# A change to a kernel

A Trainium2 kernel in raw Bass. Each change is traced through the code before it is run; then its result is given, and at the end why.

## The inputs

From the reference program:

~~~python
kernel_name = 'mk_seq_preln_d1_jaxref_r8_09df77'
_drawn_inputs = setup_inputs
def setup_inputs(seed: int=0):
    np.random.seed(seed)
    _w = jnp.asarray
    def _L0_attn_setup():
        import jax, jax.numpy as jnp
        import numpy as np
        HIDDEN = 512
        HEADS = 32
        D_K = HIDDEN // HEADS
        key = jax.random.key(seed)
        ks = jax.random.split(key, 5)
        scale = 1.0 / np.sqrt(HIDDEN)
        x = jax.random.normal(ks[0], (2, 256, HIDDEN), dtype=jnp.float32)
        w_q = jax.random.uniform(ks[1], (HIDDEN, HIDDEN), jnp.float32, -scale, scale)
        w_k = jax.random.uniform(ks[2], (HIDDEN, HIDDEN), jnp.float32, -scale, scale)
        w_v = jax.random.uniform(ks[3], (HIDDEN, HIDDEN), jnp.float32, -scale, scale)
        w_o = jax.random.uniform(ks[4], (HIDDEN, HIDDEN), jnp.float32, -scale, scale)
        return {'x': x, 'w_q': w_q, 'w_k': w_k, 'w_v': w_v, 'w_o': w_o}
    _L0_attn_in = _L0_attn_setup()
    def _L0_ffn_setup():
        import jax, jax.numpy as jnp
        import numpy as np
        import math
        SQRT7 = math.sqrt(7.0)
        EPS = 1e-05
        def int4_quant(x):
            beta = jnp.mean(jnp.abs(x), axis=-1, keepdims=True)
            x_q = jnp.clip(jnp.round(x * SQRT7 / (beta + EPS)), -8, 7)
            return x_q * (beta * SQRT7) / SQRT7
        def int8_quant(x):
            gamma = jnp.max(jnp.abs(x), axis=-1, keepdims=True)
            x_q = jnp.clip(jnp.round(x * 127.0 / (gamma + EPS)), -128, 127)
            return x_q * gamma / 127.0
        def bitlinear(x, w, scale):
            w_mean = jnp.mean(jnp.abs(w))
            w_q = jnp.clip(jnp.round(w / (w_mean + EPS)), -1.0, 1.0)
            w_eff = w_q * w_mean * scale
            return jnp.einsum('...i,oi->...o', x, w_eff)
        key = jax.random.key(seed)
        ks = jax.random.split(key, 4)
        H, I = (512, 1376)
        B, S = (2, 256)
        x = jax.random.normal(ks[0], (B, S, H), dtype=jnp.float32)
        w_gate = jax.random.uniform(ks[1], (I, H), jnp.float32, -1.0, 1.0) / np.sqrt(H)
        w_up = jax.random.uniform(ks[2], (I, H), jnp.float32, -1.0, 1.0) / np.sqrt(H)
        w_down = jax.random.uniform(ks[3], (H, I), jnp.float32, -1.0, 1.0) / np.sqrt(I)
        ones = jnp.ones((1,), jnp.float32)
        return {'x': x, 'w_gate': w_gate, 'w_up': w_up, 'w_down': w_down, 's_gate': ones, 's_up': ones, 's_down': ones}
    _L0_ffn_in = _L0_ffn_setup()
    _d = {'L0_attn_x': _L0_attn_in['x'], 'L0_attn_w_q': _L0_attn_in['w_q'], 'L0_attn_w_k': _L0_attn_in['w_k'], 'L0_attn_w_v': _L0_attn_in['w_v'], 'L0_attn_w_o': _L0_attn_in['w_o'], 'L0_ffn_w_gate': _L0_ffn_in['w_gate'], 'L0_ffn_w_up': _L0_ffn_in['w_up'], 'L0_ffn_w_down': _L0_ffn_in['w_down'], 'L0_ffn_s_gate': _L0_ffn_in['s_gate'], 'L0_ffn_s_up': _L0_ffn_in['s_up'], 'L0_ffn_s_down': _L0_ffn_in['s_down']}
    _x0 = _d['L0_attn_x']
    _d['L0_attn_x'] = jax.random.normal(jax.random.fold_in(jax.random.key(seed), 1), (2, 1024, 512), dtype=_x0.dtype)
    del _x0
    return _d
def setup_inputs(seed=0):
    import zlib
    import numpy as np
    out = dict(_drawn_inputs(seed))
    spreads = {}
    factors = {}
    for name, (base, spread) in spreads.items():
        noise = np.random.default_rng([zlib.crc32(name.encode()), seed]).standard_normal(out[name].shape)
        drawn = base * np.exp(spread * noise) if base else spread * noise
        out[name] = jnp.asarray(drawn.astype(out[name].dtype))
    for name, factor in factors.items():
        out[name] = (out[name] * factor).astype(out[name].dtype)
    return out
~~~

## The kernel

This version passes the check below. Parts that the changes do not touch are left out, as marked.

~~~python
from contextlib import ExitStack
import numpy as np
import concourse.bass as bass
from concourse import mybir
ALU = mybir.AluOpType
ACT = mybir.ActivationFunctionType
AX = mybir.AxisListType
F32 = mybir.dt.float32
BF16 = mybir.dt.bfloat16
FP16 = mybir.dt.float16
I32 = mybir.dt.int32
P = 128
BATCH, SEQ, HID = 2, 1024, 512
HEADS, DK = 32, 16
INTER = 1376
LN_EPS = 1e-5
Q_EPS = 1e-5
SQRT7 = float(np.sqrt(7.0))
MAGIC = 12582912.0
TOK = BATCH * SEQ
TILES = TOK // P
BT = SEQ // P
KT = HID // P
SH = P // DK
SUPERS = BATCH * HEADS // SH
SPB = HEADS // SH
GH = 4
HALF = 512
KEYT = SEQ // P
STEPS = 4 * KEYT
EARLY_TRANSPOSES = {8: 8, 10: 12}
AHEAD = 16
SIDE = 64
PAIRS = SH // 2
ROWS = 3 * DK
AUG = ROWS + 2
AUX_HIGH, AUX_LOW = 32768.0, 8.0
HALF_RANGE = 32768.0
EXPONENT = 0x7F800000
IT = (INTER + P - 1) // P
ILAST = INTER - (IT - 1) * P
MEAN_BANK = (3, 3, 7)
JOBS = 4 * SUPERS
UNITS = 4 * SUPERS
# ... lines 45 to 51 stand in the diff
CHAIN = (1, 0, 2)
NORM_BANK = (7, 6, 3)
CH = INTER // 4
WCOL = KT * INTER
DCOL = IT * HID
def build(nc, x, wqT, wkT, wvT, woT, wgT, wuT, wdT, s_gate, s_up, s_down, out):
    ctx = ExitStack()
    with ctx:
        def sb(name, shape, dt):
            return ctx.enter_context(nc.sbuf_tensor(name, shape, dt))
        def sem(name):
            return ctx.enter_context(nc.semaphore(name))
        parts_d = nc.dram_tensor("parts_d", [SUPERS, 2, SH, 2, DK, SEQ], FP16, kind="Internal").ap()
        att_d = nc.dram_tensor("att_d", [BATCH, 2 * DK, SH, SPB, SEQ], F32, kind="Internal").ap()
        rden_d = nc.dram_tensor("rden_d", [BATCH, SH, SPB, SEQ], F32, kind="Internal").ap()
        XV = sb("XV", [P, 4, 4096], F32)
        QK = sb("QK", [P, 2, PAIRS, 2, SEQ], FP16)
        PB = sb("PB", [P, 3, GH, HALF], F32)
        spl = sb("spl", [P, 2, 3, HALF], FP16)
        qk32 = sb("qk32", [P, 2, HALF], F32)
        Vg = sb("Vg", [P, 2, KEYT, GH, 32], F32)
        wqk = sb("wqk", [P, 2, 2, KT, HID], FP16)
        wo = sb("wo", [P, KT, HID], F32)
        OS = sb("OS", [P, 2, HALF], F32)
        tg = sb("tg", [P, KT, INTER], BF16)
        tu = sb("tu", [P, KT, INTER], BF16)
        td = sb("td", [P, IT, HID], BF16)
        ident = sb("ident", [P, P], F32)
        identb = sb("identb", [P, P], BF16)
        identh = sb("identh", [P, P], FP16)
        ones = sb("ones", [P, P], F32)
        expo = sb("expo", [P, 4], F32)
# ... lines 84 to 90 left out
        nmb = sb("nmb", [P, 4, 2, 2, 2], FP16)
        nmT = sb("nmT", [2 * GH, 2, HALF], FP16)
# ... lines 93 to 112 left out
        def xin(t):
            return XV[:, 3, t % 4 * HID:(t % 4 + 1) * HID] if 4 <= t < 8 else PB[:, 0, t % 4]
        xnr = PB[:, 1]
# ... lines 116 to 121 left out
        DQ = DCOL // 4
# ... lines 123 to 130 left out
            return tern[w][:, q * n:(q + 1) * n]
        num = [XV[:, 1, :].rearrange("p (g t) -> p g t", g=SPB), XV[:, 2, :].rearrange("p (g t) -> p g t", g=SPB)]
        rdn = QK[:, :, :, :, :].rearrange("p s q h t -> p (s q h t)").bitcast(F32).rearrange(
            "p (b g t) -> p b g t", b=BATCH, g=SPB)
        den = qk32[:, :, 0:256]
        xh = XV[:, 0, 0:1024].rearrange("p (s n) -> p s n", s=2)
        att = XV[:, 0, 1024:2048].rearrange("p (s g t) -> p s g t", s=2, g=SPB)
        junk = XV[:, 0, 2048:2560]
        hin = XV[:, 3, 0:2 * INTER].rearrange("p (s n) -> p s n", s=2)
        rel = XV[:, 3, 2 * INTER:2 * INTER + 2 * CH].rearrange("p (s n) -> p s n", s=2)
        xr = PB[:, 0]
        outt = PB[:, 1, 0:2]
        vgb = Vg[:, :, :, :, :].rearrange("p s k h d -> p (s k h d)").bitcast(BF16)
        xq = vgb[:, 0:1024].rearrange("p (s n) -> p s n", s=2)
        xqT = vgb[:, 1024:2048].rearrange("p (s k t) -> p s k t", s=2, k=KT)
        qi = spl[:, :, :, :].rearrange("p s a n -> p (s a n)").bitcast(BF16)[:, 0:2 * INTER].rearrange("p (s n) -> p s n", s=2)
        qiT = PB[:, 2].rearrange("p h n -> p (h n)").bitcast(BF16)[:, 0:2 * IT * P].rearrange(
            "p (s k t) -> p s k t", s=2, k=IT)
        wraw = [t[:, :, :].rearrange("p k n -> p (k n)").bitcast(F32)[:, 0:KT * HID].rearrange("p (k n) -> p k n", k=KT)
                for t in (td, tu)] + [wo[:, :, :]]
        wv = PB[:, 2].rearrange("p h n -> p (h n)").bitcast(FP16).rearrange("p (a k n) -> p a k n", a=2, k=KT)
        wpart = [wqk[:, 0], wqk[:, 1], wv]
        xparts = [XV[:, b, :].bitcast(FP16).rearrange("p (a k t) -> p a k t", a=2, k=KT) for b in range(BATCH)]
        crow = OS[0:1, :, :].bitcast(FP16).rearrange("p r n -> p (r n)").rearrange("p (r n) -> p r n", r=2)
        ps = ctx.enter_context(nc.psum_tensor("ps", [P, 8, 512], F32))
        x_in = [sem(f"x_in{r}") for r in range(8)]
        s_in, wo_in = sem("s_in"), sem("wo_in")
        raw_in = [sem(f"raw_in{w}") for w in range(3)]
        consts, ident_ok, id_zero = sem("consts"), sem("ident_ok"), sem("id_zero")
        bn_step, stats, var_ok, rs_ready = sem("bn_step"), sem("stats"), sem("var_ok"), sem("rs_ready")
        xn_ready, xt_psum, xt_copy = sem("xn_ready"), sem("xt_psum"), sem("xt_copy")
        v_psum, v_copy = sem("v_psum"), sem("v_copy")
# ... lines 163 to 168 stand in the diff
        aux_set, aux_in = sem("aux_set"), sem("aux_in")
        wn_in, wn_sum, wn_psum, wn_tot = [sem(f"wn_in{w}") for w in range(3)], sem("wn_sum"), sem("wn_psum"), sem("wn_tot")
        wn_pow, wn_step, wn_scale, es_ready = sem("wn_pow"), sem("wn_step"), sem("wn_scale"), sem("es_ready")
        w_high, w_low, xl_ready, v_back = sem("w_high"), sem("w_low"), sem("xl_ready"), sem("v_back")
        vg_ready, vg_ones = sem("vg_ready"), sem("vg_ones")
        s_psum, s_used = sem("s_psum"), sem("s_used")
        nm_ready, nm_step, nm_parts = sem("nm_ready"), sem("nm_step"), sem("nm_parts")
        rows_psum, rows_used = sem("rows_psum"), sem("rows_used")
        nm_in = [sem(f"nm_in{r}") for r in range(2)]
        st_psum, probs, av_done = sem("st_psum"), sem("probs"), sem("av_done")
        os_copy, os_out = sem("os_copy"), [sem(f"os_out{r}") for r in range(2)]
        den_in = [sem(f"den_in{b}") for b in range(2)]
        num_in = [sem(f"num_in{b}") for b in range(2)]
        rdn_in = [sem(f"rdn_in{b}") for b in range(2)]
        den_rec, rden_out = sem("den_rec"), sem("rden_out")
        xr_in = [sem(f"xr_in{r}") for r in range(4)]
        att_ready, o_psum, x2_ready, f_stats = sem("att_ready"), sem("o_psum"), sem("x2_ready"), sem("f_stats")
        f_bn, f_var, f_rs, xh_ready, x_abs = sem("f_bn"), sem("f_var"), sem("f_rs"), sem("xh_ready"), sem("x_abs")
        q_step, xq_ready, xq_psum, xq_copy = sem("q_step"), sem("xq_ready"), sem("xq_psum"), sem("xq_copy")
        g_psum, u_psum, rel_ready, sq_ready = sem("g_psum"), sem("u_psum"), sem("rel_ready"), sem("sq_ready")
        h_ready, hm_step, hs_ready, y_ready, qi_ready = (sem("h_ready"), sem("hm_step"), sem("hs_ready"),
                                                         sem("y_ready"), sem("qi_ready"))
        qt_psum, qt_copy, d_psum, o_ready = sem("qt_psum"), sem("qt_copy"), sem("d_psum"), sem("o_ready")
        out_done = [sem(f"out_done{r}") for r in range(4)]
        scal_ok, down_zero, waits_carried = sem("scal_ok"), sem("down_zero"), sem("waits_carried")
        block = ctx.enter_context(nc.Block())
        def own_wait(eng, semaphore, value):
            eng.wait_ge(semaphore, value)
            eng.sem_inc(waits_carried, 1)
        def first(n, limit):
            return isinstance(n, int) and n < limit
        def step_items(step):
            found = []
            for j in range(4):
                n = (step + AHEAD) * 4 + j
                found.append((n // SUP_ITEMS, n % SUP_ITEMS // UNIT_ITEMS, n % UNIT_ITEMS))
            return found
# ... lines 206 to 214 stand in the diff
            return AV_BANK + (n + 1) % 2
        def job_in(unit):
            n = unit + JOBS_AHEAD
            return n if 0 <= unit and n < JOBS else None
        def tile_bank(t):
            return t % 4 if t < BT else 6 + t % 2
        def pe_tile_transpose(pe, t):
            pe.wait_ge(xn_ready, t + 1)
            back = 4 if t < BT else 2
            if t == BT:
                pe.wait_ge(job_copy, JOBS_AHEAD)
            elif t >= back:
                pe.wait_ge(xt_copy, t - back + 1)
                pe.wait_ge(xl_ready, t - back + 1)
            for k in range(KT):
                last = nc.tensor.transpose(ps[:, tile_bank(t), k * P:(k + 1) * P], xnr[:, t % 4, k * P:(k + 1) * P], ident[:])
            last.then_inc(xt_psum, 1)
        PRODUCTS = ((0, 0), (0, 1), (1, 0))
        def pe_tile_values(pe, t, k):
            if k == 0:
                if t == 0:
                    pe.wait_ge(w_low, 3)
                    pe.wait_ge(scal_ok, 1)
                if t in (0, 4, 8, 12):
                    pe.wait_ge(xt_copy, t + 4)
                    pe.wait_ge(xl_ready, t + 4)
                if t >= 2:
                    pe.wait_ge(v_copy, t - 1)
            for m, (a, b) in enumerate(PRODUCTS):
                last = nc.tensor.matmul(ps[:, 4 + t % 2, :], xparts[t // BT][:, a, k, t % BT * P:(t % BT + 1) * P],
                                        wv[:, b, k, :], start=(k == 0 and m == 0), stop=(k == KT - 1 and m == 2))
            if k == KT - 1:
                last.then_inc(v_psum, 1)
        def pe_mean(pe, w):
            pe.wait_ge(w_tot, w + 1)
            if w == 0:
                pe.wait_ge(wn_tot, 3)
            elif w == 1:
                pe.wait_ge(w_fac, 1)
            nc.tensor.matmul(ps[:, MEAN_BANK[w], 8 * w:8 * w + 1], ones[:], wtot[:, w:w + 1], start=True, stop=True)\
                .then_inc(w_psum, 1)
        def pe_norm(pe, w):
            pe.wait_ge(wn_sum, CHAIN.index(w) + 1)
            nc.tensor.matmul(ps[:, NORM_BANK[w], w:w + 1], ones[:], sqsum[:, w:w + 1], start=True, stop=True)\
                .then_inc(wn_psum, 1)
        def pe_job(pe, n, m):
            sup, qk, half = job_of(n)
# ... lines 262 to 268 stand in the diff
                    pe.wait_ge(xt_copy, 4 + 4 * half)
                    pe.wait_ge(xl_ready, 4 + 4 * half)
                    if n >= 2:
                        pe.wait_ge(job_copy, n - 1)
            group = sup % SPB
            last = nc.tensor.matmul(ps[:, job_bank(n), :], wqk[:, qk, a, k, group * P:(group + 1) * P],
# ... lines 275 to 280 stand in the diff
            set_, half = unit // 2, unit % 2
            at = item_at(sup, unit, k)
            if k == 0:
                if unit == 0:
                    pe.wait_ge(k_stack, sup * 64 + 64)
                if unit < 2:
                    pe.wait_ge(q_stack[half], sup * 64 + 64)
            if at < S_BANKS:
                pe.wait_ge(xt_copy, BT)
                pe.wait_ge(xl_ready, BT)
            else:
                pe.wait_ge(s_used, at - S_BANKS + 1)
            rows = slice(side * SIDE, side * SIDE + ROWS)
            nc.tensor.matmul(ps[:, at % S_BANKS, :],
                             QK[rows, sup % 2, 2 * set_ + p, 0, half * HALF + qt * P:half * HALF + (qt + 1) * P],
                             QK[rows, sup % 2, 2 * set_ + p, 1, kh * HALF:(kh + 1) * HALF],
                             start=True, stop=True).then_inc(s_psum, 1)
        def pe_max_rows(pe, unit):
            pe.wait_ge(nm_parts, unit + 1)
# ... lines 300 to 310 stand in the diff
            last.then_inc(rows_psum, 1)
# ... lines 312 to 318 stand in the diff
                if sup == 0 and unit == 0:
# ... lines 320 to 329 stand in the diff
        def pe_av(pe, sup, step):
            unit, kt = step // KEYT, step % KEYT
            set_, at = unit // 2, sup * 4 + unit
            pe.wait_ge(probs, sup * 4 * STEPS + (4 * step + 4))
# ... lines 334 to 347 stand in the diff
            def item(step, j):
                ahead, unit, k = step_items(step)[j]
                if not (last and ahead):
# ... lines 351 to 376 stand in the diff
            pe.wait_ge(att_ready, t + 1)
            if not first(t, 1):
                pe.wait_ge(x2_ready, t)
            for g in range(SPB):
                last = nc.tensor.matmul(ps[:, 0, :], att[:, r % 2, g, :], wo[:, g, :],
                                        start=(g == 0), stop=(g == SPB - 1))
            last.then_inc(o_psum, 1)
        def pe_xq_transpose(pe, t, r):
            pe.wait_ge(xq_ready, t + 1)
            if not first(t, 2):
                pe.wait_ge(qt_copy, (t - 1) * 2)
            dst = ps[:, 1, :].bitcast(BF16)
            for k in range(KT):
                last = nc.tensor.transpose(dst[:, k * P:(k + 1) * P], xq[:, r % 2, k * P:(k + 1) * P], identb[:])
            last.then_inc(xq_psum, 1)
        def pe_gate_up(pe, t, r):
            pe.wait_ge(xq_copy, t + 1)
            for c in range(4):
                n = t * 4 + c
                for w, bank, ready, used in ((tg, 2, g_psum, rel_ready), (tu, 4, u_psum, h_ready)):
                    if not first(n, 2):
                        pe.wait_ge(used, n - 1)
                    for k in range(KT):
                        last = nc.tensor.matmul(ps[:, bank + c % 2, 0:CH], xqT[:, r % 2, k, :],
                                                w[:, k, c * CH:(c + 1) * CH], start=(k == 0), stop=(k == KT - 1))
                    last.then_inc(ready, 1)
        def pe_inner_transpose(pe, t, r):
            pe.wait_ge(qi_ready, t + 1)
            if not first(t, 1):
                pe.wait_ge(qt_copy, t * 2)
            for k in range(IT):
                n = P if k < IT - 1 else ILAST
                dst = ps[:, 6, :].bitcast(BF16)[0:n, k * P:(k + 1) * P] if k < 8 else \
                    ps[:, 1, :].bitcast(BF16)[0:n, (k - 4) * P:(k - 3) * P]
                last = nc.tensor.transpose(dst, qi[:, r % 2, k * P:k * P + n], identb[:])
                if k in (7, IT - 1):
                    last.then_inc(qt_psum, 1)
        def pe_down(pe, t, r):
# ... lines 415 to 417 left out
            for k in range(IT):
                n = P if k < IT - 1 else ILAST
                last = nc.tensor.matmul(ps[:, 7, :], qiT[0:n, r % 2, k, :], td[0:n, k, :],
                                        start=(k == 0), stop=(k == IT - 1))
            last.then_inc(d_psum, 1)
        def positions(eng, one):
            def at(p, r):
                def tile(delta):
                    t = p + delta
                    return (t, (r + delta) % 4) if not isinstance(t, int) or 0 <= t < TILES else None
# ... lines 428 to 440 left out
        def _(pe):
# ... lines 442 to 451 left out
            for n in range(JOBS_AHEAD):
                for m in range(3 * KT):
                    pe_job(pe, n, m)
                if n == 0:
                    pe.wait_ge(xt_copy, BT)
                    pe.wait_ge(xl_ready, BT)
                    pe_norm(pe, 2)
                if n == 3:
                    pe.wait_ge(s_in, 48)
                    nc.tensor.matmul(ps[:, 4, 0:3], ones[0:1, :], srow[:], start=True, stop=True).then_inc(s_psum3, 1)
            pe_mean(pe, 0)
            pe.wait_ge(ident_ok, 3)
            item = 0
            def items(n):
                for k in range(item, item + n):
                    pe_scores(pe, 0, k // UNIT_ITEMS, k % UNIT_ITEMS)
                return item + n
            for t in range(TILES):
# ... lines 470 to 472 left out
                for k in range(KT):
                    pe_tile_values(pe, t, k)
                    item = items(1)
                    if item == 44:
                        pe_max_rows(pe, 0)
                if t == 4:
                    pe_mean(pe, 1)
            for sup in range(SUPERS):
                pe_superunit(pe, sup, sup == SUPERS - 1)
            pe.wait_ge(os_copy, UNITS)
            pe.wait_ge(s_used, SUP_ITEMS * SUPERS)
            pe.wait_ge(rows_used, UNITS)
            pe.wait_ge(wo_in, 64)
            for w in range(3):
                pe.wait_ge(w_tern[w], 4)
            pe.wait_ge(w_fac, 3)
            def one(tile):
                stage(tile, 0, lambda t, r: pe_gate_up(pe, t, r))
                stage(tile, -1, lambda t, r: pe_inner_transpose(pe, t, r))
                stage(tile, 2, lambda t, r: pe_attention_out(pe, t, r))
                stage(tile, 1, lambda t, r: pe_xq_transpose(pe, t, r))
                stage(tile, -1, lambda t, r: pe_down(pe, t, r))
            positions(pe, one)
        def act_tile_copy(act, t):
            b = t // BT
            if t == BT:
                act.wait_ge(w_tern[0], 4)
                act.wait_ge(w_tern[1], 4)
            act.wait_ge(xt_psum, t + 1)
            nc.scalar.activation(xparts[b][:, 0, :, t % BT * P:(t % BT + 1) * P],
                                 ps[:, tile_bank(t), :].rearrange("p (k t) -> p k t", k=KT), ACT.Copy, scale=X_SCALE)\
                .then_inc(xt_copy, 1)
        def act_value_copy(act, t):
            act.wait_ge(v_psum, t + 1)
            if t == 0:
                act.wait_ge(v_back, 1)
            if t == 4:
                act.wait_ge(w_tern[0], 1)
            nc.scalar.activation(XV[:, 3 - t // BT, t % BT * HID:(t % BT + 1) * HID], ps[:, 4 + t % 2, :], ACT.Copy,
                                 scale=vback[:, 1:2])\
                .then_inc(v_copy, 1)
        def act_job(act, n):
# ... lines 515 to 521 stand in the diff
            nc.scalar.activation(wpart[w][:, 0].bitcast(BF16), wraw[w], ACT.Square, accum_out=sqsum[:, w:w + 1])\
                .then_inc(wn_sum, 1)
        def act_weights(act, w, c, n):
            act.wait_ge(wn_scale, CHAIN.index(w) + 1)
            act.wait_ge(wn_sum, CHAIN.index(w) + 1)
            nc.scalar.activation(wpart[w][:, 0, :, c:c + n], wraw[w][:, :, c:c + n], ACT.Copy, scale=wscale[:, w:w + 1])\
                .then_inc(w_high, 1)
        def wsum_first(w, q):
            return q == (GATE_ORDER[0] if w == 0 else 0)
        def act_abs(act, w, q):
            if w == 1 and q == 0:
                act.wait_ge(w_low, 4)
            if wsum_first(w, q):
                act.wait_ge(raw_in[w], 16 * (4, 1, 5)[w])
                if w == 2:
                    act.wait_ge(down_zero, 1)
            nc.scalar.activation(ternq(w, q), raw(w, q), ACT.Abs, accum_out=wsum[:, w, q:q + 1]).then_inc(w_abs, 1)
        def act_round(act, w, q):
            if wsum_first(w, q):
                act.wait_ge(consts, 3)
                act.wait_ge(w_fac, w + 1)
            act.wait_ge(w_abs, 4 * w + 4)
            nc.scalar.activation(raw(w, q), raw(w, q), ACT.Identity, bias=magic[:], scale=wrec[:, w:w + 1])\
                .then_inc(w_round[w], 1)
        exp_reg = nc.scalar.alloc_register("exp_reg")
        def act_exp(act, sup, step, i):
            n = sup * 4 * STEPS + 4 * step + i
            at = sup * STEPS + step
# ... lines 550 to 565 stand in the diff
                at, r = sup * 4 + step // KEYT, step % KEYT
                if r == 2 and at + 1 < UNITS:
# ... lines 568 to 579 stand in the diff
                act_sums(act, UNITS - 1)
        def act_abs_x(act, t, r):
            act.wait_ge(xh_ready, t + 1)
            if not first(t, 2):
                act.wait_ge(xq_ready, t - 1)
            if not first(t, 1):
                act.wait_ge(x_abs, t)
            nc.scalar.activation(junk, xh[:, r % 2, :], ACT.Abs, accum_out=bsum[:, r % 2:r % 2 + 1]).then_inc(x_abs, 1)
        def act_xq_copy(act, t, r):
            act.wait_ge(xq_psum, t + 1)
            if not first(t, 2):
                act.wait_ge(u_psum, (t - 1) * 4)
            nc.scalar.activation(xqT[:, r % 2].rearrange("p k t -> p (k t)"), ps[:, 1, :].bitcast(BF16)[:, 0:HID],
                                 ACT.Copy).then_inc(xq_copy, 1)
        def act_gate(act, t, r):
            for c in range(4):
                n = t * 4 + c
                act.wait_ge(g_psum, n + 1)
                if not first(n, 2):
                    act.wait_ge(h_ready, n - 1)
                nc.scalar.activation(rel[:, c % 2, :], ps[:, 2 + c % 2, 0:CH], ACT.Relu,
                                     scale=agu[:, r % 2, 0:1]).then_inc(rel_ready, 1)
                act.wait_ge(rel_ready, n + 1)
                nc.scalar.activation(rel[:, c % 2, :], rel[:, c % 2, :], ACT.Square).then_inc(sq_ready, 1)
        def act_inner_round(act, t, r):
            act.wait_ge(hs_ready, t + 1)
            nc.scalar.activation(hin[:, r % 2, :], hin[:, r % 2, :], ACT.Identity, bias=magic[:],
                                 scale=hm[:, r % 2, 5:6]).then_inc(y_ready, 1)
        def act_inner_copy(act, t, r):
            act.wait_ge(qt_psum, t * 2 + 1)
            if not first(t, 1):
                act.wait_ge(d_psum, t)
            nc.scalar.activation(qiT[:, r % 2, 0:8, :].rearrange("p k t -> p (k t)"), ps[:, 6, :].bitcast(BF16),
                                 ACT.Copy).then_inc(qt_copy, 1)
            act.wait_ge(qt_psum, t * 2 + 2)
            src = ps[:, 1, :].bitcast(BF16)
            nc.scalar.activation(qiT[:, r % 2, 8:10, :].rearrange("p k t -> p (k t)"), src[:, 4 * P:6 * P], ACT.Copy)
            nc.scalar.activation(qiT[0:ILAST, r % 2, 10, :], src[0:ILAST, 6 * P:7 * P], ACT.Copy).then_inc(qt_copy, 1)
        @block.scalar
        def _(act):
# ... lines 620 to 632 left out
            act_job(act, 0)
            act_abs(act, 0, GATE_ORDER[0])
            act_job(act, 1)
            act_abs(act, 0, GATE_ORDER[1])
            act_job(act, 2)
            act_abs(act, 0, GATE_ORDER[2])
            act_weights(act, 2, 0, HID)
            act_job(act, 3)
            act_abs(act, 0, GATE_ORDER[3])
            act_job(act, 4)
            act_weights(act, 1, 256, 256)
            act_job(act, 5)
            act_round(act, 0, GATE_ORDER[0])
            act_round(act, 0, GATE_ORDER[1])
            for t in range(TILES):
# ... lines 648 to 706 left out
        def dve_factor(dve, w):
            dve.wait_ge(w_psum, w + 1)
            nc.vector.tensor_scalar(wmean[:, w:w + 1], ps[:, MEAN_BANK[w], 8 * w:8 * w + 1], 1.0 / (INTER * HID), None, ALU.mult)\
# ... lines 710 to 715 left out
            nc.vector.reciprocal(wrec[:, w:w + 1], wrec[:, w:w + 1]).then_inc(w_fac, 1)
        def dve_total_squares(dve, w):
            c = CHAIN.index(w)
            dve.wait_ge(wn_psum, c + 1)
            nc.vector.tensor_scalar(sqtot[:, w:w + 1], ps[:, NORM_BANK[w], w:w + 1], 1e-30, None, ALU.max).then_inc(wn_tot, 1)
# ... lines 721 to 742 left out
        def dve_weights(dve, w, c, n, order):
            dve.wait_ge(w_high, order)
            nc.vector.scalar_tensor_tensor(out=wpart[w][:, 1, :, c:c + n], in0=wraw[w][:, :, c:c + n], scalar=wscale[:, w:w + 1],
                                           in1=wpart[w][:, 0, :, c:c + n], op0=ALU.mult, op1=ALU.subtract).then_inc(w_low, 1)
        def dve_tile_rest(dve, t):
            dve.wait_ge(xt_copy, t + 1)
            high = xparts[t // BT][:, 0, :, t % BT * P:(t % BT + 1) * P]
            nc.vector.scalar_tensor_tensor(out=xparts[t // BT][:, 1, :, t % BT * P:(t % BT + 1) * P],
                                           in0=ps[:, tile_bank(t), :].rearrange("p (k t) -> p k t", k=KT), scalar=X_SCALE,
                                           in1=high, op0=ALU.mult, op1=ALU.subtract).then_inc(xl_ready, 1)
        def dve_round(dve, w, q):
            if q == 0:
                dve.wait_ge(w_fac, w + 1)
# ... lines 756 to 762 left out
        def dve_max(dve, sup, unit, k):
            qt, p, side, kh = item_of(k)
            idx = qt * 4 + side * 2 + p
# ... lines 766 to 770 left out
            nc.vector.tensor_reduce(mx[:, v % 2, idx, kh:kh + 1], ps[:, at % S_BANKS, :], AX.X, ALU.max).then_inc(s_used, 1)
            if k == UNIT_ITEMS - 1:
# ... lines 773 to 792 left out
        def dve_x2(dve, t, r):
            dve.wait_ge(o_psum, t + 1)
            dve.wait_ge(xr_in[r], xr_count(t, r))
            nc.vector.tensor_tensor(xr[:, r, :], ps[:, 0, :], xr[:, r, :], ALU.add).then_inc(x2_ready, 1)
# ... lines 797 to 827 left out
        def dve_inner(dve, t, r):
            for c in range(4):
# ... lines 830 to 834 left out
                nc.vector.tensor_tensor(hin[:, r % 2, c * CH:(c + 1) * CH], ps[:, 4 + c % 2, 0:CH], rel[:, c % 2, :],
# ... lines 836 to 861 left out
        def dve_out(dve, t, r):
# ... lines 863 to 865 left out
            nc.vector.scalar_tensor_tensor(out=outt[:, r % 2, :], in0=ps[:, 7, :], scalar=hm[:, r % 2, 6:7],
# ... lines 867 to 870 left out
        def _(dve):
# ... lines 872 to 906 left out
            nc.vector.tensor_copy(scal[:], ps[:, 4, 0:3]).then_inc(scal_ok, 1)
# ... lines 908 to 913 left out
            for k in range(4 * AHEAD):
                dve_max(dve, 0, k // UNIT_ITEMS, k % UNIT_ITEMS)
# ... lines 916 to 953 left out
        def pool_split_job(pool, n):
            s = n % 2
            own_wait(pool, job_copy, n + 1)
            if n >= 2:
                own_wait(pool, parts_out[s], 32 * (n // 2))
            cast(spl[:, s, 0, :], qk32[:, s, :]).then_inc(spl_step, 1)
            own_wait(pool, spl_step, n + 1)
            nc.gpsimd.tensor_tensor(spl[:, s, 1, :], qk32[:, s, :], spl[:, s, 0, :], ALU.subtract).then_inc(job_split, 1)
# ... lines 962 to 978 left out
        def pool_values(pool, sup, set_, batch, group):
# ... lines 980 to 984 left out
            src = src[:, :, bass.ds(group * P + set_ * 64, 64)].rearrange("p k (h d) -> p k h d", h=GH)
            nc.gpsimd.tensor_copy(Vg[:, set_, :, :, 0:DK], src).then_inc(vg_ready, 1)
        def pool_superunit(pool, sup, batch, group, nbatch, ngroup, last):
            for step in range(0, STEPS, KEYT):
                at = sup * 4 + step // KEYT
                if at + 1 < UNITS:
                    pool_split_max(pool, (at + 1) // 4, (at + 1) % 4)
                if job_in(at - 1):
                    pool_split_job(pool, job_in(at - 1))
                if step == 0:
                    own_wait(pool, av_done, sup * STEPS)
                    pool_values(pool, sup, 1, batch, group)
# ... lines 997 to 1003 left out
        def pool_att(pool, t, r):
# ... lines 1005 to 1007 left out
            else:
                b, at = t // 8, (t % 8) * P
                flat = XV[:, 1:3, :].rearrange("p a n -> p (a n)")
                a = flat[:, bass.ds(b * 4096, 4096)].rearrange("p (g t) -> p g t", g=SPB)[:, :, bass.ds(at, P)]
                flat = rdn.rearrange("p b g t -> p (b g t)")
                d = flat[:, bass.ds(b * 4096, 4096)].rearrange("p (g t) -> p g t", g=SPB)[:, :, bass.ds(at, P)]
# ... lines 1014 to 1030 left out
        def _(pool):
# ... lines 1032 to 1053 left out
            g.memset(Vg[:, :, :, :, :], 1.0).then_inc(vg_ones, 1)
# ... lines 1055 to 1065 left out
            for job in range(1, JOBS_AHEAD):
# ... lines 1067 to 1074 left out
            own_wait(pool, v_copy, TILES)
            for sup in range(SUPERS):
                pool_superunit(pool, sup, sup // SPB, sup % SPB, (sup + 1) // SPB, (sup + 1) % SPB, sup == SUPERS - 1)
# ... lines 1078 to 1081 left out
        def sp_parts_out(sp, n):
            sup, qk, half = job_of(n)
            sp.wait_ge(job_split, n + 1)
            for part in range(2):
                dst = parts_d[sup, qk, :, part, :, half * HALF:(half + 1) * HALF]
                sp.dma_start(dst, spl[:, n % 2, part, :]).then_inc(parts_out[n % 2], 16)
        def sp_stack(sp, sup, qk, start, n, landed):
            heads = parts_d[sup, qk].rearrange("(p s) a d t -> s (a d) p t", s=2)
            for side in range(2):
                at = side * SIDE
                high, both = heads[side, 0:DK, :, start:start + n], heads[side, :, :, start:start + n]
                for first_row, src in ((0, high), (DK, both)) if qk == 0 else ((0, both), (2 * DK, high)):
                    rows = src.shape[0]
                    sp.dma_start(QK[at + first_row:at + first_row + rows, sup % 2, :, qk, start:start + n], src)\
# ... lines 1096 to 1102 left out
        def sp_stack_q(sp, sup, half):
            sp.wait_ge(parts_out[half], sup * 64 + 64)
            sp_stack(sp, sup, 0, half * HALF, HALF, q_stack[half])
        def sp_aux_rows(sp, buf):
            sp.wait_ge(aux_set, 2)
            for side in range(2):
                for r in range(2):
                    row = side * SIDE + ROWS + r
                    sp.dma_start(QK[row:row + 1, buf, :, 1, :],
                                 crow[:, r, :].unsqueeze(1).broadcast_to([1, PAIRS, SEQ])).then_inc(aux_in, 16)
        def sp_max_rows(sp, at):
            sup, unit = at // 4, at % 4
            set_, half = unit // 2, unit % 2
            sp.wait_ge(rows_used, at + 1)
            for side in range(2):
                row = side * SIDE + ROWS
                sp.dma_start(QK[row:row + 2, sup % 2, 2 * set_:2 * set_ + 2, 0, half * HALF:(half + 1) * HALF],
                             nmT[side * GH:(side + 1) * GH, at % 2, :]).then_inc(nm_in[half], 16)
        def sp_sums_out(sp, at):
            unit, batch, group = at % 4, at // 4 // SPB, at // 4 % SPB
            gl, half = unit // 2, unit % 2
            dst = att_d[batch, :, gl * GH:(gl + 1) * GH, group, half * HALF:(half + 1) * HALF]
            sp.wait_ge(os_copy, at + 1)
            sp.dma_start(dst.rearrange("x h t -> h x t"), OS[:, at % 2, :]).then_inc(os_out[at % 2], 16)
        def sp_superunit(sp, sup, last):
            for unit in range(4):
                at = sup * 4 + unit
                n = job_in(at - 1)
# ... lines 1131 to 1134 left out
                if at + 1 < UNITS:
# ... lines 1136 to 1148 left out
            if last:
                sp_sums_out(sp, UNITS - 1)
# ... lines 1151 to 1156 left out
        def sp_rdn_in(sp, b):
            sp.wait_ge(rden_out, 16 * b + 16)
            for g in range(SPB):
# ... lines 1160 to 1163 left out
        def sp_tail_loads(sp):
# ... lines 1165 to 1167 left out
            for g in range(SPB):
                sp.dma_start(wo[:, g, :], woT[g * P:(g + 1) * P, :].rearrange("(h d) n -> d h n", d=DK)).then_inc(wo_in, 16)
            for r in range(2):
                sp.wait_ge(os_out[r], 32 * SPB + 16)
            sp_den_in(sp, 0)
        def sp_down_loads(sp):
            w = wdT[0:(IT - 1) * P, :].rearrange("(k p) n -> p k n", p=P)
            half = 2 * DQ
            for s, c0 in ((0, 0), (3, half)):
                k0, off = c0 // HID, c0 % HID
                dst, src_k, c = XV[:, s, 0:half], k0, 0
                if off:
                    sp.dma_start(dst[:, 0:HID - off], w[:, k0, off:HID]).then_inc(raw_in[2], 16)
                    c, src_k = HID - off, k0 + 1
                n = min((half - c) // HID, IT - 1 - src_k)
                sp.dma_start(dst[:, c:c + n * HID].rearrange("p (k n) -> p k n", n=HID), w[:, src_k:src_k + n, :])\
                    .then_inc(raw_in[2], 16)
                c, src_k = c + n * HID, src_k + n
                if src_k < IT - 1:
                    sp.dma_start(dst[:, c:half], w[:, src_k, 0:half - c]).then_inc(raw_in[2], 16)
                else:
                    sp.dma_start(dst[0:ILAST, c:half], wdT[(IT - 1) * P:, :]).then_inc(raw_in[2], 16)
        @block.sync
        def _(sp):
# ... lines 1192 to 1212 left out
            sp.dma_start(raw_u.rearrange("p (k n) -> p k n", k=KT), wuT.rearrange("(k p) n -> p k n", p=P))\
# ... lines 1214 to 1257 left out
            for r in range(4):
                sp.wait_ge(out_done[r], 4 * TILES)
# ... lines 1260 to 1278 left out
~~~

## The check

Each version is built for the chip and then run in the instruction-level simulator with its race detector on. The run must end, and the outputs must be finite and agree with the reference within bounds. A version can fail by a data race, a semaphore race, a deadlock, NaN or inf, wrong values, a read of memory that it has not written, or a refusal by the build. The simulator fills memory that was never written with NaN and refuses most reads of bytes that still belong to an earlier tile.

## Change 1, to the kernel above

~~~diff
--- before.py
+++ after.py
@@ -45,7 +45,7 @@
 UNIT_ITEMS = 32
 SUP_ITEMS = 4 * UNIT_ITEMS
 JOBS_AHEAD = 6
-S_BANKS, T_BANK, T_BANKS, AV_BANK = 3, 3, 3, 6
+S_BANKS, T_BANK, T_BANKS, AV_BANK, JOB_BANK = 3, 3, 3, 6, 7
 X_SCALE = 1024.0
 W_SCALE = 16.0
 GATE_ORDER = (3, 2, 0, 1)
@@ -163,6 +163,7 @@
         w_abs, w_tot, w_psum, w_fac, w_step = sem("w_abs"), sem("w_tot"), sem("w_psum"), sem("w_fac"), sem("w_step")
         w_round, w_min, w_tern = ([sem(f"{name}{w}") for w in range(3)] for name in ("w_round", "w_min", "w_tern"))
         s_psum3 = sem("s_psum3")
+        job_top = sem("job_top")
         job_psum, job_copy, job_split, spl_step = sem("job_psum"), sem("job_copy"), sem("job_split"), sem("spl_step")
         parts_out = [sem(f"parts_out{r}") for r in range(2)]
         k_stack, q_stack = sem("k_stack"), [sem(f"q_stack{h}") for h in range(2)]
@@ -206,9 +207,20 @@
         def item_at(sup, unit, k):
             return sup * SUP_ITEMS + unit * UNIT_ITEMS + k
         def item_of(k):
-            return k // 8, k // 4 % 2, 1 - k % 2, k // 2 % 2
-        def av_bank(unit):
-            return AV_BANK + unit % 2
+            return k % 16 // 4, k // 2 % 2, 1 - k // 16, k % 2
+        def ring_of_scores(n):
+            return n + ((n - 8) // UNIT_ITEMS + 1 if n >= 8 else 0)
+        def ring_of_rows(unit):
+            return (unit - 1) * (UNIT_ITEMS + 1) + 8
+        def pe_ring_free(pe, q):
+            q -= T_BANKS
+            if q < 0:
+                return
+            before = (q - 8) // (UNIT_ITEMS + 1) + 1 if q >= 8 else 0
+            if q >= 8 and (q - 8) % (UNIT_ITEMS + 1) == 0:
+                pe.wait_ge(rows_used, before + 1)
+            else:
+                pe.wait_ge(probs, q - before + 1)
         def job_of(n):
             return n // 4, 1 - n % 4 // 2, n % 2
         def job_bank(n):
@@ -262,7 +274,8 @@
             k, (a, b) = m // 3, PRODUCTS[m % 3]
             if m == 0:
                 if n >= JOBS_AHEAD:
-                    pe.wait_ge(rows_used, n - JOBS_AHEAD + 2)
+                    pe.wait_ge(rows_used, 1)
+                    pe.wait_ge(job_copy, n)
                     pe.wait_ge(w_low, 5)
                 else:
                     pe.wait_ge(w_low, 2 - qk)
@@ -275,6 +288,23 @@
                                     xparts[sup // SPB][:, b, k, half * HALF:(half + 1) * HALF],
                                     start=(m == 0), stop=(m == 3 * KT - 1))
             if m == 3 * KT - 1:
+                last.then_inc(job_psum, 1)
+        def pe_job_half(pe, n, m):
+            sup, qk, half = job_of(n)
+            k, (a, b) = m % 12 // 3, PRODUCTS[m % 3]
+            if m == 12:
+                pe.wait_ge(job_top, n - JOBS_AHEAD + 1)
+            if m == 0:
+                pe.wait_ge(rows_used, 1)
+                pe.wait_ge(job_copy, n)
+                pe.wait_ge(w_low, 5)
+            group, rows = sup % SPB, slice(m // 12 * SIDE, m // 12 * SIDE + SIDE)
+            last = nc.tensor.matmul(ps[:, JOB_BANK, :], wqk[rows, qk, a, k, group * P:(group + 1) * P],
+                                    xparts[sup // SPB][rows, b, k, half * HALF:(half + 1) * HALF],
+                                    start=(m == 0), stop=(m == 6 * KT - 1))
+            if m == 3 * KT - 1:
+                last.then_inc(job_top, 1)
+            if m == 6 * KT - 1:
                 last.then_inc(job_psum, 1)
         def pe_scores(pe, sup, unit, k):
             qt, p, side, kh = item_of(k)
@@ -300,11 +330,11 @@
             if unit == 0:
                 pe.wait_ge(xt_copy, TILES)
                 pe.wait_ge(xl_ready, TILES)
-            elif unit == 1:
-                pe.wait_ge(rows_used, 1)
+                bank = JOB_BANK
             else:
-                pe.wait_ge(os_copy, unit - 1)
-            dst = ps[0:2 * GH, av_bank(unit + (1 if unit == 0 else 0)), :].bitcast(FP16)
+                pe_ring_free(pe, ring_of_rows(unit))
+                bank = T_BANK + ring_of_rows(unit) % T_BANKS
+            dst = ps[0:2 * GH, bank, :].bitcast(FP16)
             for qt in range(4):
                 last = nc.tensor.transpose(dst[:, qt * P:(qt + 1) * P],
                                            nmb[:, qt, :, :, :].rearrange("p s a h -> p (s a h)"), identh[:])
@@ -312,7 +342,7 @@
         def pe_scoresT(pe, sup, step, i):
             unit, kt = step // KEYT, step % KEYT
             set_, half = unit // 2, unit % 2
-            side, p = i // 2, i % 2
+            side, p = i % 2, i // 2
             n = sup * 4 * STEPS + 4 * step + i
             if kt == 0 and i == 0:
                 pe.wait_ge(nm_in[half], sup * 64 + 32 * (set_ + 2))
@@ -320,10 +350,9 @@
                     pe.wait_ge(aux_in, 128)
                     pe.wait_ge(v_copy, TILES)
                     pe.wait_ge(w_fac, 2)
-            if n >= T_BANKS:
-                pe.wait_ge(probs, n - T_BANKS + 1)
+            pe_ring_free(pe, ring_of_scores(n))
             rows = slice(side * SIDE, side * SIDE + AUG)
-            nc.tensor.matmul(ps[:, T_BANK + n % T_BANKS, :],
+            nc.tensor.matmul(ps[:, T_BANK + ring_of_scores(n) % T_BANKS, :],
                              QK[rows, sup % 2, 2 * set_ + p, 1, kt * P:(kt + 1) * P],
                              QK[rows, sup % 2, 2 * set_ + p, 0, half * HALF:(half + 1) * HALF],
                              start=True, stop=True).then_inc(st_psum, 1)
@@ -334,14 +363,14 @@
             if kt == 0:
                 if unit % 2 == 0:
                     pe.wait_ge(vg_ready, sup * 2 + (set_ + 1))
-                if job_in(at - 1):
-                    pe.wait_ge(job_copy, job_in(at - 1) + 1)
-                if at > 0:
-                    pe.wait_ge(rows_used, at + 1)
-                if at == UNITS - 1:
-                    pe.wait_ge(w_fac, 3)
+                if at == 0:
+                    pe.wait_ge(job_copy, JOBS_AHEAD)
+                    pe.wait_ge(xt_copy, TILES)
+                    pe.wait_ge(xl_ready, TILES)
+                else:
+                    pe.wait_ge(os_copy, at)
             for h in range(GH):
-                last = nc.tensor.matmul(ps[32 * h:32 * h + 32, av_bank(at), :], Vg[:, set_, kt, h, :],
+                last = nc.tensor.matmul(ps[32 * h:32 * h + 32, AV_BANK, :], Vg[:, set_, kt, h, :],
                                         PB[:, (sup * STEPS + step) % 3, h, :], start=(kt == 0), stop=(kt == KEYT - 1))
             last.then_inc(av_done, 1)
         def pe_superunit(pe, sup, last):
@@ -351,26 +380,41 @@
                     pe_scores(pe, sup + ahead, unit, k)
             for step in range(STEPS):
                 at, r = sup * 4 + step // KEYT, step % KEYT
-                item(step, 0)
+                first_piece = 3 * r
+                def piece(i):
+                    if job_in(at):
+                        pe_job_half(pe, job_in(at), first_piece + i)
                 pe_scoresT(pe, sup, step, 0)
-                if job_in(at) and r >= 2:
-                    for m in range(2 * r - 4, 2 * r - 2):
-                        pe_job(pe, job_in(at), m)
-                item(step, 1)
-                item(step, 2)
-                pe_scoresT(pe, sup, step, 1)
-                pe_scoresT(pe, sup, step, 2)
+                if r < 4:
+                    item(step, 0)
+                    pe_scoresT(pe, sup, step, 1)
+                    pe_scoresT(pe, sup, step, 2)
+                    item(step, 1)
+                    piece(0)
+                    pe_scoresT(pe, sup, step, 3)
+                    piece(1)
+                    item(step, 2)
+                    piece(2)
+                    item(step, 3)
+                else:
+                    piece(0)
+                    item(step, 0)
+                    pe_scoresT(pe, sup, step, 1)
+                    pe_scoresT(pe, sup, step, 2)
+                    piece(1)
+                    item(step, 1)
+                    pe_scoresT(pe, sup, step, 3)
+                    item(step, 2)
+                    piece(2)
+                    item(step, 3)
+                if last and step == 20:
+                    pe_mean(pe, 2)
                 if step > 0:
                     pe_av(pe, sup, step - 1)
                 elif sup > 0:
                     pe_av(pe, sup - 1, STEPS - 1)
-                item(step, 3)
-                pe_scoresT(pe, sup, step, 3)
                 if r == 1 and at + 1 < UNITS:
                     pe_max_rows(pe, at + 1)
-                if last and step == 20:
-                    pe.wait_ge(rows_used, UNITS)
-                    pe_mean(pe, 2)
             if last:
                 pe_av(pe, sup, STEPS - 1)
         def pe_attention_out(pe, t, r):
@@ -515,7 +559,8 @@
             act.wait_ge(job_psum, n + 1)
             if n >= 2:
                 act.wait_ge(job_split, n - 1)
-            nc.scalar.activation(qk32[:, n % 2, :], ps[:, job_bank(n), :], ACT.Copy,
+            bank = job_bank(n) if n < JOBS_AHEAD else JOB_BANK
+            nc.scalar.activation(qk32[:, n % 2, :], ps[:, bank, :], ACT.Copy,
                                  scale=1.0 / (X_SCALE * W_SCALE)).then_inc(job_copy, 1)
         def act_squares(act, w):
             act.wait_ge(wn_in[w], 16)
@@ -550,16 +595,17 @@
             act.wait_ge(st_psum, n + 1)
             if i == 0 and at >= 3:
                 act.wait_ge(av_done, at - 2)
-            nc.scalar.activation(PB[:, at % 3, 2 * (i % 2) + i // 2, :], ps[:, T_BANK + n % T_BANKS, :],
+            nc.scalar.activation(PB[:, at % 3, i, :], ps[:, T_BANK + ring_of_scores(n) % T_BANKS, :],
                                  ACT.Exp, scale=exp_reg).then_inc(probs, 1)
         def act_sums(act, at):
             act.wait_ge(av_done, KEYT * (at + 1))
             act.wait_ge(os_out[at % 2], 16 * (at // 2 + 1))
-            nc.scalar.activation(OS[:, at % 2, :], ps[:, av_bank(at), :], ACT.Copy).then_inc(os_copy, 1)
+            nc.scalar.activation(OS[:, at % 2, :], ps[:, AV_BANK, :], ACT.Copy).then_inc(os_copy, 1)
         def act_rows(act, at):
             act.wait_ge(rows_psum, at + 1)
             act.wait_ge(nm_in[at % 2], 32 * (at // 2 + 1))
-            nc.scalar.activation(nmT[:, at % 2, :], ps[0:2 * GH, av_bank(at + (1 if at == 0 else 0)), :].bitcast(FP16)[:, 0:HALF],
+            bank = T_BANK + ring_of_rows(at) % T_BANKS if at else JOB_BANK
+            nc.scalar.activation(nmT[:, at % 2, :], ps[0:2 * GH, bank, :].bitcast(FP16)[:, 0:HALF],
                                  ACT.Copy).then_inc(rows_used, 1)
         def act_superunit(act, sup, last):
             for step in range(STEPS):
@@ -568,12 +614,12 @@
                     act_rows(act, at + 1)
                 act_exp(act, sup, step, 0)
                 act_exp(act, sup, step, 1)
-                if r == 0 and job_in(at - 1):
-                    act_job(act, job_in(at - 1))
-                if r == 1 and at > 0:
+                act_exp(act, sup, step, 2)
+                if r == 7 and job_in(at):
+                    act_job(act, job_in(at))
+                act_exp(act, sup, step, 3)
+                if r == 0 and at > 0:
                     act_sums(act, at - 1)
-                act_exp(act, sup, step, 2)
-                act_exp(act, sup, step, 3)
                 if last and step in (12, 14, 16, 18):
                     act_abs(act, 2, (step - 12) // 2)
             if last:
~~~

### Trace

1. The diff, hunk by hunk.
 - Constants: `JOB_BANK = 7` is added; the AV bank stays 6.
 - Semaphore `job_top` is added.
 - `item_of` is permuted. `ring_of_scores`, `ring_of_rows` and `pe_ring_free` are added; `av_bank` goes.
 - `pe_job` swaps a `rows_used` wait for `rows_used, 1` and `job_copy, n` on late jobs.
 - `pe_job_half` is new: 24 matmuls of 64 rows each into bank 7.
 - `pe_max_rows`: unit 0 uses bank 7, later units a ring bank of 3 to 5.
 - `pe_scoresT`: side and p swap, and the bank and the wait come from the ring.
 - `pe_av`: always bank 6, with new waits.
 - `pe_superunit`: new interleaving; `pe_mean(pe, 2)` moves and loses its `rows_used` wait.
 - ACT: job bank, PB index, sums bank, rows bank, and new positions for `act_job` and `act_sums`.

2. Sizes. SH = 128//16 = 8, so SUPERS = 2*32//8 = 8, UNITS = 32 and JOBS = 32. STEPS = 32, and score n = sup*128 + 4*step + i runs 0..1023, 32 per unit.

3. `item_of`: qt = k%16//4, p = k//2%2, side = 1-k//16, kh = k%2. For k = 0..31 every (qt, p, side, kh) appears once. `dve_max` and `pe_scores` call the same function, so bank `at % S_BANKS` and the mx slot agree. The unseen lines of `dve_max` cannot be checked. The permutation itself closes as a bijection.

4. PB index. Before, side = i//2 and p = i%2 went to 2*(i%2)+i//2 = 2p+side. After, side = i%2 and p = i//2 go to slot i = 2p+side. This is the same head order for `pe_av`.

5. Half jobs. m = 3r+i covers 0..23 over r = 0..7. `k = m % 12 // 3` and `PRODUCTS[m % 3]` cover 12 products on rows 0:64, then 12 on rows 64:128. Do two row tiles write bank 7 at once? The Trainium skill page on PSUM says that different row tiles in one bank must be synchronised. `job_top` rises on m = 11, and m = 12 waits for n-5: 1 for job 6, 2 for job 7. The next job's m = 0 waits `job_copy >= n`, which follows the previous m = 23 through `act.wait_ge(job_psum, n + 1)`. The collision closes. `start` is set only on m = 0, and `job_psum` rises once, at m = 23.

6. Bank 7, other users. Rows of unit 0 are written there after `xt_copy`/`xl_ready >= TILES`, and job 6 waits `rows_used >= 1`. The last job is 31, at unit 25. `pe_mean(pe, 2)` comes at unit 30 (sup 7, step 20). Is the copy of job 31 ordered before it? The copy feeds `pool_split_job`, then `sp_parts_out`, then `sp_stack_q`, and `pe_scores` for sup 7 waits `q_stack[half]` while sup 6 is running. It is ordered. The mean's reader is covered before the tail by `pe.wait_ge(w_fac, 3)`.

7. Bank 6. `pe_av` for unit at, kt 0, is issued in step r = 1 and waits `os_copy >= at`. ACT issues `act_sums(at-1)` in r = 0 after four exps and waits `av_done >= 8*at`. The eighth AV of unit at-1 is issued by PE in r = 0 after all four scoresT, so there is no cycle. Unit 0 waits `job_copy >= 6` and the tile copies.

8. ACT job placement. In r = 7 ACT does exp 0, 1, 2, then the job, then exp 3. PE's scoresT 3 needs only the exp three ring entries back, which is exp 0. Piece 2 comes after items that wait on DVE's `s_used`, not on ACT. This closes.

9. Ring order for a first unit. Unit 0: scores 0..7 take ring 0..7, rows of unit 1 take (1-1)*33+8 = 8, and score 8 takes 8+1 = 9. PE issues rows at the end of r = 1, after score 7. Score 10 takes ring 11, and `q -= T_BANKS` gives 8: `before` = 1, so the wait is `rows_used >= 2`. ACT does `act_rows(1)` at the start of r = 2, before the exp of score 8. Units 0 and 1 make 2, so it is met.

10. Middle, unit 10: scores 320..327 take ring 330..337, rows of unit 11 take 338 and score 328 takes 339. Score 330 takes 341, giving q = 338, (338-8) = 330 = 33*10 and before = 11. The wait is `rows_used >= 12`, and rows of units 0..11 are 12. Good.

11. Last unit, 31. Does the ring still hold a rows entry? In `pe_superunit` PE issues `pe_max_rows` only `if r == 1 and at + 1 < UNITS`; here at+1 = 32, so none. `ring_of_scores` has no such limit:
 - score 1000: 1000 + 992//32 + 1 = 1032;
 - score 1001: 1033;
 - score 1002: 1002 + 994//32 + 1 = 1034.
 Ring 1031 belongs to a rows tile of unit 32 that does not exist.

12. The wait at score 1002 (sup 7, step 26, i = 2): q = 1034-3 = 1031. 1031-8 = 1023 = 33*31, so before = 31+1 = 32 and the remainder is 0. The branch taken is `pe.wait_ge(rows_used, before + 1)`, which is `rows_used >= 33`.

13. Can `rows_used` reach 33? Its increment stands in `act_rows`, once per call. ACT calls `act_rows(act, at + 1)` under `r == 2 and at + 1 < UNITS`, giving units 1..31, and unit 0 comes from the prologue: 32 in all. A call for unit 32 would need `rows_psum >= 33`, while PE's transposes for units 0..31 raise it 32 times. PE could not raise it later either, as it is stopped at this wait. The left-out prologue cannot supply a 33rd rows result without a matching `rows_psum`. The final `pe.wait_ge(rows_used, UNITS)` agrees that 32 is the total.

14. Consequence: PE stops before score 1002. ACT stops in `act.wait_ge(st_psum, n + 1)` for n = 1002, and `av_done` and `os_copy` stop, so SP's last sums never leave. Nothing can release it, whatever the schedule.

15. Anything earlier? The remaining ring waits hold. Score 3 waits `probs >= 1`. Rows at ring 33*at+8 look back to ring 33*at+5 and wait `probs >= 32*at+6`. Banks 3 to 5 start after `w_fac >= 2` and `v_copy >= TILES`. No race shows in the printed lines.

16. Forecast: the halves of the jobs, the bank moves and the reordering hold. The ring arithmetic asks for a rows tile after the final unit, and PE waits for `rows_used` 33 when only 32 increments exist. That hang is certain on every schedule.

Verdict before the run: it deadlocks (chance of passing: 3 in 100).

### Result

The version deadlocked.

~~~text
DeadlockException: Deadlock detected!
simulate(): machine quiescent with 42 timeline(s) still parked — deadlock:
  core 0 I-10264: parked on SemWait { wait: SyncWait { sync_type: semaphore, id: 177, ant_name: Some("st_psum"), wait_mode: sem_ge_imm, wait_value: Some(1003), wait_reg: None }, receive_overhead_ns: 8 }
  core 0 I-13132: parked on SemWait { wait: SyncWait { sync_type: semaphore, id: 196, ant_name: Some("o_psum"), wait_mode: sem_ge_imm, wait_value: Some(1), wait_reg: None }, receive_overhead_ns: 11 }
  core 0 I-14583: parked on SemWait { wait: SyncWait { sync_type: semaphore, id: 198, ant_name: Some("f_stats"), wait_mode: sem_ge_imm, wait_value: Some(1), wait_reg: None }, receive_overhead_ns: 8 }
  core 0 I-15220: parked on SemWait { wait: SyncWait { sync_type: semaphore, id: 180, ant_name: Some("os_copy"), wait_mode: sem_ge_imm, wait_value: Some(32), wait_reg: None }, receive_overhead_ns: 0 }
  core 0 I-6814: parked on SemWait { wait: SyncWait { sync_type: semaphore, id: 174, ant_name: Some("rows_used"), wait_mode: sem_ge_imm, wait_value: Some(33), wait_reg: None }, receive_overhead_ns: 29 }
[cut]
~~~

## Trying a fix

Steps 11 to 13 found this fault: the `rows_used` wait for 33 is the one derived in step 12, and `st_psum` at 1003 is ACT waiting for score 1002. The repair ends the rows entries at unit 31 in both the numbering and its inverse, keeping probability waits.

~~~diff
--- before.py
+++ after.py
@@ -210,5 +210,5 @@
             return k % 16 // 4, k // 2 % 2, 1 - k // 16, k % 2
         def ring_of_scores(n):
-            return n + ((n - 8) // UNIT_ITEMS + 1 if n >= 8 else 0)
+            return n + (min((n - 8) // UNIT_ITEMS + 1, UNITS - 1) if n >= 8 else 0)
         def ring_of_rows(unit):
             return (unit - 1) * (UNIT_ITEMS + 1) + 8
@@ -217,6 +217,6 @@
             if q < 0:
                 return
-            before = (q - 8) // (UNIT_ITEMS + 1) + 1 if q >= 8 else 0
-            if q >= 8 and (q - 8) % (UNIT_ITEMS + 1) == 0:
+            before = min((q - 8) // (UNIT_ITEMS + 1) + 1, UNITS - 1) if q >= 8 else 0
+            if 8 <= q < ring_of_rows(UNITS) and (q - 8) % (UNIT_ITEMS + 1) == 0:
                 pe.wait_ge(rows_used, before + 1)
             else:
~~~

Scores 1000 to 1023 now take ring 1031 to 1054, and every lookback from 1031 up waits `probs >= q - 30`, the exact exp that last read the bank. Score 1002 looks back to 1030 less one, ring 1030 being score 999, so no wait exceeds available counts. PE and ACT share the numbering. The remaining risk is a race or tail fault in code that the hang kept from running, some of it unprinted; it seems modest. Chance of passing: 86 in 100.

The patched version passed the check.

The run confirms that the program ends with correct outputs in the simulator; the patched version was not run on a chip. The patch cures the fault and gives up no overlap and no part of the change. The two hunks were not tested apart. The forecast's "looks back to 1030 less one" is wrong: score 1002 takes ring 1033 and looks back to 1030, so it waits `probs >= 1000`, the exp of score 999.

## Why change 1 failed

The deciding rule comes from the code: a wait above the total of all increments never ends. A chip would hang too. Before the change, banks 3 to 5 held only transposed scores in this loop, and the wait was `probs, n - T_BANKS + 1`, at most 1021 of 1024 exps. The rows tiles stood in the AV banks under waits of their own, so no formula had to know where they end.

The trace in hindsight. The forecast of the trace was right, and steps 11 to 13 decided it. Step 13 takes unit 0's `act_rows` from left-out lines, and step 3 leaves the hidden lines of `dve_max` open. The patched version keeps the half jobs, the moves to banks 6 and 7 and the new order, and it passes the check. No second fault showed.

To carry over. When two kinds of tile share a bank ring by a closed formula, evaluate it for the last unit and compare each wait value with the total number of increments, especially where one kind is not issued for a unit past the end.
